# A change to a kernel

A Trainium2 kernel in Tile for eight cores. Each change is traced through the code before it is run; then its result is given, and at the end why.

## The inputs

From the reference program:

~~~python
kernel_name = 'mk_decoder_preln_d1_seqx_r4_003765'
~~~

The reference program's inputs, by name, type and shape, before any split over the cores:

~~~text
x: bfloat16 [4, 1024, 256]
ctx_2048: bfloat16 [4, 64, 512]
L0_attn_w_qkva: bfloat16 [256, 768]
L0_attn_gamma: bfloat16 [256]
L0_xattn_Wq: bfloat16 [256, 1024]
L0_xattn_Wkv: bfloat16 [512, 2048]
L0_xattn_null_kv: bfloat16 [2, 64]
L0_xattn_Wout: bfloat16 [1024, 256]
L0_xattn_ln_scale: bfloat16 [256]
L0_xattn_ln_bias: bfloat16 [256]
L0_ffn_w_gate: bfloat16 [1024, 256]
L0_ffn_w_up: bfloat16 [1024, 256]
L0_ffn_w_down: bfloat16 [256, 1024]
~~~

## The kernel

This version passes the check below. Parts that the changes do not touch are left out, as marked.

~~~python
import concourse.bass as bass
import concourse.tile as tile
from concourse import mybir
from concourse.libnrt import PhysicalAddress, get_dma_mask_from_physical, logical_to_physical_core_id
ALU = mybir.AluOpType
ACTF = mybir.ActivationFunctionType
AX = mybir.AxisListType
ET = mybir.EngineType
BF = mybir.dt.bfloat16
F32 = mybir.dt.float32
F16 = mybir.dt.float16
ALL = ("core_a", "core_b", "hbm")
MAGIC = 12582912.0
def input_shard_spec():
    return {
        "x": (("core_a", "core_b"), None, None),
        "L0_xattn_Wq": (None, ALL),
        "L0_xattn_Wout": (ALL, None),
        "L0_ffn_w_gate": (ALL, None),
        "L0_ffn_w_up": (ALL, None),
        "L0_ffn_w_down": (None, ALL),
    }
def _peers(arm):
    base = arm.logical - arm.logical % 8
    def to(rank):
        ph = logical_to_physical_core_id(base + rank, arm.pa.node_id)
        pa = PhysicalAddress.from_phys(ph, node_id=arm.pa.node_id)
        mask = get_dma_mask_from_physical(arm.pa.phys, ph)
        return dict(pid=pa.pnc, routing_id=pa.rid, dma_engine_mask=mask)
    def frm(rank):
        ph = logical_to_physical_core_id(base + rank, arm.pa.node_id)
        return bin(get_dma_mask_from_physical(ph, arm.pa.phys)).count("1")
    return arm.logical % 8, to, frm
SIM_SAFE = 75.0
Q4_FLOOR = 1e-5 * (1e-5 ** 0.5)
def kernel(tc, ins, outs):
    nc = tc.nc
    V, S, G, T = nc.vector, nc.scalar, nc.gpsimd, nc.tensor
    x = ins["x"]
    def AP(k):
        t = ins[k]
        return t[tuple(slice(None) for _ in t.shape)]
    out = outs[0]
    GROUP = [list(range(8))]
# ... lines 45 to 48 left out
    ):
        def big(name, dt=F32, shape=None):
            return pp.tile(shape or [128, 1024], dt, name=name, tag="big", bufs=2)
        def sm(name, dt=F32, shape=None):
            return pp.tile(shape or [128, 512], dt, name=name, tag="sm", bufs=4)
        def ct(name, shape, dt):
            return cp.tile(shape, dt, name=name)
        xt = ct("xt", [128, 8, 256], BF)
        xsrc = x[0].rearrange("(t p) d -> p t d", p=128)
        nc.sync.dma_start(out=xt[:, 0:4], in_=xsrc[:, 0:4])
        S.dma_start(out=xt[:, 4:8], in_=xsrc[:, 4:8])
        ctx = ct("ctx", [128, 2, 512], BF)
        nc.sync.dma_start(out=ctx[:], in_=AP("ctx_2048").rearrange("(b2 b) k c -> (b k) b2 c", b=2))
        wq = ct("wq", [128, 2, 128], BF)
        nc.sync.dma_start(out=wq[:], in_=AP("L0_xattn_Wq").rearrange("(c p) n -> p c n", p=128))
        pid = nc.sync.partition_id()
        half = pid % 2
        wqkva = ct("wqkva", [128, 2, 3, 128], BF)
        wsrc = AP("L0_attn_w_qkva").rearrange("(c p) (g n) -> p c g n", p=128, g=3)
        for c in range(2):
            nc.sync.dma_start(out=wqkva[:, c], in_=wsrc[:, c, :, bass.ds(half * 128, 128)])
        wkv = ct("wkv", [128, 4, 2, 128], BF)
        kvsrc = AP("L0_xattn_Wkv").rearrange("(c p) (g n) -> p c g n", p=128, g=2)
        for g in range(2):
            nc.sync.dma_start(out=wkv[:, :, g, :], in_=kvsrc[:, :, g, bass.ds(pid * 128, 128)])
        gam = ct("gam", [128, 2], BF)
        nc.sync.dma_start(out=gam[:], in_=AP("L0_attn_gamma").rearrange("(c p) -> p c", p=128))
        wo = ct("wo", [128, 256], BF)
        nc.sync.dma_start(out=wo[:], in_=AP("L0_xattn_Wout"))
        nkv = ct("nkv", [128, 2], BF)
        nsrc = AP("L0_xattn_null_kv").rearrange("g d -> d g")
        for h2 in range(2):
            nc.sync.dma_start(out=nkv[h2 * 64:h2 * 64 + 64], in_=nsrc)
# ... lines 82 to 97 left out
        onesb = ct("onesb", [128, 128], BF)
        V.memset(onesb[:], 1.0)
        ident = ct("ident", [128, 128], BF)
        G.affine_select(out=ident[:], in_=onesb[:], pattern=[[-1, 128]], compare_op=ALU.is_equal, fill=0.0, base=0, channel_multiplier=1)
# ... lines 102 to 105 left out
        wst = ct("wst", [128, 4], F32)
        m1536 = ct("m1536", [128, 1], F32)
# ... lines 108 to 114 left out
        nkb = ct("nkb", [128, 2, 2], BF)
# ... lines 116 to 118 left out
        idenh = ct("idenh", [128, 128], F16)
# ... lines 120 to 122 left out
        for R in range(8):
            G.memset(hsel[0:64, R, 2 * R:2 * R + 1], 1.0)
            G.memset(hsel[64:128, R, 2 * R + 1:2 * R + 2], 1.0)
        esel = ct("esel", [16, 8, 128], BF)
        def warm(n):
            pwm = big("pwm", F32, [128, 512])
            for _ in range(n):
                T.matmul(pwm[:], lhsT=wrm[:, 0:128], rhs=wrm[:], start=True, stop=True)
        yT = ct("yT", [128, 2, 512], BF)
        av = ct("av", [128, 8, 520], BF)
        wsg = ct("wsg", [128, 8, 4], F32)
        fw = ct("fw", [128, 8, 768], BF)
        fin = ct("fin", [128, 4, 8, 256], BF)
        with tc.collective(
            replica_groups=GROUP,
            shared_outs=[yT[:], av[:], wsg[:], fw[:], fin[:]],
            sems=8,
        ) as cc:
            s_y, s_av, s_ws, s_fw, *s_fin = cc.sems
            mv1 = ct("mv1", [128, 8, 2], F32)
            r1 = ct("r1", [128, 8], F32)
            xnT = ct("xnT", [128, 2, 2, 512], BF)
            a_s = ct("a_sig", [128, 2, 512], F32)
            sc = ct("scan", [128, 2, 512], F32)
# ... lines 147 to 150 left out
            wom = ct("wom", [128, 1], F32)
            woc = ct("woc", [128, 256], BF)
            wqT = ct("wqT", [128, 2, 128], BF)
            snd = ct("snd", [128, 4, 2, 520], BF)
            tv = ct("tv", [128, 8], F32)
            def stat1(t):
                st = wp.tile([128, 6], F32, name="st1", bufs=4)
                V.bn_stats(st[:], xt[:, t])
                V.bn_aggr(mv1[:, t], st[:])
            def tvar(hf):
                h_ = slice(4 * hf, 4 * hf + 4)
                V.tensor_scalar(tv[:, h_], mv1[:, h_, 1], 1e-5, 1e-24 / 256.0, ALU.add, ALU.mult)
                V.tensor_tensor(tv[:, h_], tv[:, h_], mv1[:, h_, 1], ALU.max)
            def norm1(hf):
                px = sm("px", BF, [128, 2, 512])
                for t in range(4):
                    xn = wp.tile([128, 256], BF, name="xn", bufs=8)
                    tt = hf * 4 + t
                    V.tensor_scalar(xn[:], xt[:, tt], mv1[:, tt, 0:1], r1[:, tt:tt + 1], ALU.subtract, ALU.mult)
                    for c in range(2):
                        T.transpose(px[:, c, t * 128:(t + 1) * 128], xn[:, c * 128:(c + 1) * 128], ident[:])
                return px
            def evac1(hf, px):
                V.tensor_scalar(xnT[:, hf, 0], px[:, 0], gamf[:, 0:1], None, ALU.mult)
                S.mul(xnT[:, hf, 1], px[:, 1], gamf[:, 1:2])
            def proj(hf, g):
                d = sm("pqkv%d" % g)
                for c in range(2):
                    T.matmul(d[:], lhsT=wqkva[:, c, g], rhs=xnT[:, hf, c], start=(c == 0), stop=(c == 1))
                return d
            ALLE = {ET.PE, ET.Activation, ET.DVE, ET.Pool}
            with tc.manual_schedule(engines=ALLE):
                warm(10)
                sts = [wp.tile([128, 6], F32, name="st1", bufs=6) for _ in range(6)]
                for t in range(4):
                    V.bn_stats(sts[t][:], xt[:, t])
                for t in range(4):
                    V.bn_aggr(mv1[:, t], sts[t][:])
                s67 = ct("s67", [128, 2], F32)
                q67 = ct("q67", [128, 2], F32)
                n67 = ct("n67", [128, 2], F32)
                jx = ct("jx", [128, 256], BF)
                for i in range(2):
                    S.activation(jx[:], xt[:, 6 + i], ACTF.Identity, accum_out=s67[:, i:i + 1])
                S.mul(n67[:], s67[:], -1.0 / 256.0)
                S.mul(mv1[:, 6:8, 0], s67[:], 1.0 / 256.0)
                for i in range(2):
                    S.activation(jx[:], xt[:, 6 + i], ACTF.Square, bias=n67[:, i:i + 1], accum_out=q67[:, i:i + 1])
                S.mul(mv1[:, 6:8, 1], q67[:], 1.0 / 256.0)
                for t in (4, 5):
                    V.bn_stats(sts[t][:], xt[:, t])
                for t in (4, 5):
                    V.bn_aggr(mv1[:, t], sts[t][:])
                V.tensor_scalar(tv[:], mv1[:, :, 1], 1e-5, 1e-24 / 256.0, ALU.add, ALU.mult)
                V.tensor_tensor(tv[:], tv[:], mv1[:, :, 1], ALU.max)
                lv = ct("lv1", [128, 8], F32)
                S.activation(lv[:], tv[:], ACTF.Ln)
# ... lines 208 to 212 left out
                for c in range(4):
                    for b2 in range(2):
                        T.transpose(pc[:, c, b2 * 128:(b2 + 1) * 128], ctx[:, b2, c * 128:(c + 1) * 128], ident[:])
                S.copy(wqT[:], pw[:])
                S.activation(jx[:], wo[:], ACTF.Copy, accum_out=wos[:])
                S.preload_act_table_set("sigmoid_and_others")
                V.tensor_copy(ctxT[:], pc[:])
                G.tensor_scalar(wom[:], wos[:], -1.0 / 256.0, None, ALU.mult)
                G.tensor_scalar(woc[:], wo[:], wom[:], None, ALU.add)
                for h2 in range(2):
                    ps_ = slice(h2 * 64, h2 * 64 + 64)
                    G.tensor_scalar(nkb[ps_, 0, h2:h2 + 1], nkv[ps_, 0:1], 0.125, None, ALU.mult)
                    G.tensor_copy(nkb[ps_, 1, h2:h2 + 1], nkv[ps_, 1:2])
                warm(2)
                pk = big("pk", F32, [128, 2, 256])
                def kvmm(g):
                    for c in range(4):
                        T.matmul(pk[:, g], lhsT=wkv[:, c, g], rhs=ctxT[:, c], start=(c == 0), stop=(c == 3))
                def kvev(g, dst, scl):
                    for h2 in range(2):
                        ps_ = slice(h2 * 64, h2 * 64 + 64)
                        S.activation(dst[ps_, :, h2, :], pk[ps_, g].rearrange("p (b k) -> p b k", b=4), ACTF.Copy, scale=scl)
                pxs = [sm("px", BF, [128, 2, 512]) for _ in range(2)]
                def xn1(tt):
                    hf, t = tt // 4, tt % 4
                    xn = wp.tile([128, 256], BF, name="xn", bufs=8)
                    V.tensor_scalar(xn[:], xt[:, tt], mv1[:, tt, 0:1], r1[:, tt:tt + 1], ALU.subtract, ALU.mult)
                    for c in range(2):
                        T.transpose(pxs[hf][:, c, t * 128:(t + 1) * 128], xn[:, c * 128:(c + 1) * 128], ident[:])
                kvmm(0)
                for tt in range(4):
                    xn1(tt)
                kvmm(1)
                xn1(4)
                V.tensor_tensor(xnT[:, 0], pxs[0][:], gam[:].unsqueeze(2).to_broadcast([128, 2, 512]), ALU.mult)
                kvev(0, kb, 0.125)
                a0 = proj(0, 2)
                S.activation(a_s[:, 0], a0[:], ACTF.Sigmoid)
                kv0 = proj(0, 1)
                for tt in range(5, 8):
                    xn1(tt)
                V.tensor_tensor(xnT[:, 1], pxs[1][:], gam[:].unsqueeze(2).to_broadcast([128, 2, 512]), ALU.mult)
                V.tensor_tensor_scan(sc[:, 0], a_s[:, 0], kv0[:], 0.0, ALU.mult, ALU.add)
                a1 = proj(1, 2)
                S.activation(a_s[:, 1], a1[:], ACTF.Sigmoid)
                kvev(1, vb, 1.0)
                q0 = proj(0, 0)
# ... lines 260 to 291 left out
                for g in range(2):
                    for i in range(4):
                        T.transpose(pes[g][:, i], hsel[:, g * 4 + i], ident[:])
                    V.tensor_copy(esel[:, g * 4:g * 4 + 4], pes[g][:])
                cc.wait_inc(s_y, n_y.pop(), acquire=[yT[:]])
                warm(2)
                wfj = ct("wfj", [128, 256], BF)
                for m in range(3):
                    S.activation(wfj[:], wf[:, m], ACTF.Abs, accum_out=wsum[:, m:m + 1])
                sqA = ct("sqA", [128, 2, 4, 128], BF)
                S.activation(sqA[:], snd[:, :, 0, 0:256].rearrange("p b (c j) -> p c b j", c=2), ACTF.Square)
                sqN = ct("sqN", [128, 2, 2], BF)
                S.activation(sqN[:].rearrange("p c h -> p (c h)"), snd[:, 0, 0, 512:516], ACTF.Square)
                S.preload_act_table_set("natural_log_exp_and_others")
                x2 = ct("x2", [128, 4, 256], F32)
                x2b = ct("x2b", [128, 4, 256], F32)
                mv2 = ct("mv2", [128, 4, 2], F32)
                r2 = ct("r2", [128, 4], F32)
                x2T = ct("x2T", [128, 2, 512], BF)
                def norm2(u):
                    px2 = sm("px2", BF, [128, 2, 256])
                    for i in range(2):
                        t = 2 * u + i
                        x2n = wp.tile([128, 256], BF, name="x2n")
                        V.tensor_scalar(x2n[:], x2[:, t], mv2[:, t, 0:1], r2[:, t:t + 1], ALU.subtract, ALU.mult)
                        for c in range(2):
                            T.transpose(px2[:, c, i * 128:(i + 1) * 128], x2n[:, c * 128:(c + 1) * 128], ident[:])
                    S.copy(x2T[:, :, u * 256:(u + 1) * 256], px2[:])
                def sums():
                    wsp = sm("wsp", F32, [128, 4])
                    T.matmul(wsp[:], lhsT=ones[:], rhs=wsum[:], start=True, stop=True)
                    pnrm = big("pnrm", F32, [128, 1024])
                    for c in range(2):
                        T.matmul(pnrm[:, 0:512], lhsT=onesb[:], rhs=sqA[:, c].rearrange("p b j -> p (b j)"), start=(c == 0), stop=(c == 1))
                    for c in range(2):
                        T.matmul(pnrm[:, 512:514], lhsT=onesb[:], rhs=sqN[:, c], start=(c == 0), stop=(c == 1))
                    V.tensor_copy(wst[:, 0:3], wsp[:, 0:3])
                    V.tensor_reduce(wst[:, 3:4], pnrm[:, 0:514], axis=AX.X, op=ALU.max)
                    return cc.remote_dma_broadcast_einops(wsg[:], wst[:], remote_sem=s_ws, repeat="R p f -> S p R f")
                pys = []
                for u in range(2):
                    py = sm("py", BF, [128, 2, 256])
                    pys.append(py)
                    for i in range(2):
# ... lines 336 to 339 left out
                lvs = [wp.tile([128, 2], F32, name="lv2") for _ in range(2)]
                def stats2(u):
                    s2s = [wp.tile([128, 6], F32, name="st2") for _ in range(2)]
                    for i in range(2):
                        V.bn_stats(s2s[i][:], x2[:, 2 * u + i])
                    for i in range(2):
                        V.bn_aggr(mv2[:, 2 * u + i], s2s[i][:])
                    us = slice(2 * u, 2 * u + 2)
                    S.activation(lvs[u][:], mv2[:, us, 1], ACTF.Ln, bias=eps5[:])
                    S.activation(r2[:, us], lvs[u][:], ACTF.Exp, scale=-0.5)
                V.tensor_tensor(x2[:, 0:2], pys[0][:], xo[:, 0:2], ALU.add)
                stats2(0)
                V.tensor_tensor(x2[:, 2:4], pys[1][:], xo[:, 2:4], ALU.add)
                norm2(0)
                stats2(1)
                n_ws = sums()
                norm2(1)
                for t in range(4):
                    G.tensor_tensor(x2b[:, t], x2[:, t], lnbb[:], ALU.add)
                cc.wait_inc(s_av, n_av, acquire=[av[:]])
                cc.wait_inc(s_ws, n_ws, acquire=[wsg[:]])
                anul = ct("anul", [128, 2, 16], BF)
                for c in range(2):
                    V.tensor_copy(anul[:, c].rearrange("p (r n) -> p r n", r=8), av[:, :, 512 + 2 * c:514 + 2 * c])
                nsel = ct("nsel", [128, 2, 16], BF)
                for o in range(2):
                    V.tensor_copy(nsel[:, o].rearrange("p (r n) -> p r n", r=8), av[:, :, 516 + 2 * o:518 + 2 * o])
                nbad = ct("nbad", [128, 1], F32)
                V.tensor_reduce(nbad[:], wsg[:, :, 3:4].rearrange("p r f -> p f r"), axis=AX.X, op=ALU.max)
                wmean = ct("wmean", [128, 3], F32)
                V.tensor_reduce(wmean[:], wsg[:, :, 0:3].rearrange("p r f -> p f r"), axis=AX.X, op=ALU.add)
                bad = ct("bad", [128, 1], mybir.dt.int32)
                V.tensor_scalar(bad[:], nbad[:], (SIM_SAFE / 16.0) ** 2, None, ALU.is_gt)
                V.tensor_scalar(wmean[:], wmean[:], 1.0 / 262144.0, 1e-5, ALU.mult, ALU.max)
                wsc = ct("wsc", [128, 3], F32)
# ... lines 375 to 377 left out
                for m in range(3):
                    V.tensor_scalar(th[:, m], wf[:, m], wsc[:, m:m + 1], 1536.0, ALU.mult, ALU.add)
                V.tensor_scalar(th[:], th[:], -1536.0, 1.0, ALU.add, ALU.min)
                V.tensor_scalar(tb[:], th[:], -1.0, None, ALU.max)
                P = ct("P", [128, 8, 512], BF)
                Pn = ct("Pn", [16, 512], BF)
                vwn = ct("vwn", [16, 256], BF)
                H = [slice(0, 256), slice(256, 512)]
                for u in range(2):
                    for R4 in range(2):
                        pst = big("pst", F32, [128, 4, 256])
                        for i in range(4):
                            R = R4 * 4 + i
                            for c in range(2):
                                T.matmul(pst[:, i], lhsT=av[:, R, c * 128:(c + 1) * 128], rhs=x2T[:, c, H[u]], start=(c == 0), stop=(c == 1))
                        S.activation(P[:, R4 * 4:R4 * 4 + 4, H[u]], pst[:], ACTF.Exp)
                    pnt = sm("pnt", F32, [16, 256])
                    for c in range(2):
                        T.matmul(pnt[:], lhsT=anul[:, c], rhs=x2T[:, c, H[u]], start=(c == 0), stop=(c == 1))
                    S.activation(Pn[:, H[u]], pnt[:], ACTF.Exp)
                pvn = sm("pvn", BF, [16, 256])
                for o in range(2):
                    T.transpose(pvn[:, o * 128:(o + 1) * 128], nsel[:, o], ident[:])
                V.tensor_copy(vwn[:], pvn[:])
                with tc.If(nc.values_load(bad[0:1, 0:1], engines=[ET.PE, ET.DVE, ET.Activation], min_val=0, max_val=1) != 0, preferred_fallthrough_block=False):
                    mT = ct("mT", [16, 512], BF)
                    pmT = sm("pmT", BF, [16, 512])
                    for t in range(4):
# ... lines 406 to 412 left out
                        nmx = wp.tile([128, 16], F32, name="nmx")
                        V.tensor_reduce(nmx[:], ps[:].rearrange("p (h k) -> p h k", h=16), axis=AX.X, op=ALU.max, negate=True)
                        nmb = wp.tile([128, 16], BF, name="nmb")
# ... lines 416 to 418 left out
                    for u in range(2):
# ... lines 420 to 425 left out
                        for R4 in range(2):
                            pst = big("pst2", F32, [128, 4, 256])
                            for i in range(4):
                                R = R4 * 4 + i
# ... lines 430 to 434 left out
                def denom(u):
                    pz = sm("pz", F32, [16, 256])
                    for R in range(8):
                        T.matmul(pz[:], lhsT=hsel[:, R], rhs=P[:, R, H[u]], start=(R == 0), stop=False)
                    T.matmul(pz[:], lhsT=ident[0:16, 0:16], rhs=Pn[:, H[u]], start=False, stop=True)
                    lz = wp.tile([16, 256], F32, name="lz")
                    S.activation(lz[:], pz[:], ACTF.Ln)
                    S.activation(rT[:, H[u]], lz[:], ACTF.Exp, scale=-1.0)
                def bcast(u, R4):
                    pb = big("pb", F32, [128, 4, 256])
                    for i in range(4):
                        T.matmul(pb[:, i], lhsT=esel[:, R4 * 4 + i], rhs=rT[:, H[u]], start=True, stop=True)
                    V.tensor_tensor(P[:, R4 * 4:R4 * 4 + 4, H[u]], P[:, R4 * 4:R4 * 4 + 4, H[u]], pb[:], ALU.mult)
                denom(0)
                fsnd = ct("fsnd", [128, 768], BF)
                pt = sm("pt", BF, [128, 768])
                for m in range(3):
                    for c in range(2):
                        T.transpose(pt[:, (m * 2 + c) * 128:(m * 2 + c + 1) * 128], tb[:, m, c * 128:(c + 1) * 128], ident[:])
                V.tensor_copy(fsnd[:], pt[:])
                n_fw = cc.remote_dma_broadcast_einops(fw[:], fsnd[:], remote_sem=s_fw, repeat="R p f -> S p R f")
                cc.wait_inc(s_fw, n_fw, acquire=[fw[:]])
                denom(1)
                S.preload_act_table_set("silu_and_others")
                V.tensor_tensor(Pn[:, H[0]], Pn[:, H[0]], rT[:, H[0]], ALU.mult)
                bcast(0, 0)
                bcast(0, 1)
                bcast(1, 0)
                x3 = ct("x3", [128, 4, 256], F32)
                res = ct("res", [128, 4, 256], BF)
                gu = ct("gu", [128, 4, 2], F32)
                gd = ct("gd", [128, 4, 1], F32)
                fl = ct("fl", [128, 4, 1], F32)
# ... lines 468 to 477 left out
                pos = {}
                def oproj(u):
                    po = sm("po", F32, [128, 2, 256])
                    pos[u] = po
                    for i in range(2):
                        t = 2 * u + i
                        tsl = slice(t * 128, (t + 1) * 128)
                        for R in range(8):
                            T.matmul(po[:, i], lhsT=P[:, R, tsl], rhs=av[:, R, 256:512], start=(R == 0), stop=False)
                        T.matmul(po[:, i], lhsT=Pn[:, tsl], rhs=vwn[:], start=False, stop=True)
                def ln3(u):
                    us = slice(2 * u, 2 * u + 2)
                    for i in range(2):
                        jk = wp.tile([128, 256], BF, name="jk")
                        S.activation(jk[:], pos[u][:, i], ACTF.Square, accum_out=ssq[:, 2 * u + i:2 * u + i + 1])
                    G.tensor_scalar(ssq[:, us], ssq[:, us], 1.0 / 256.0, 1e-6, ALU.mult, ALU.add)
                    G.tensor_tensor(r3[:, us], ssq[:, us], nh[:].to_broadcast([128, 2]), ALU.pow)
                    t1s = [wp.tile([128, 256], F32, name="t1") for _ in range(2)]
                    for i in range(2):
                        t = 2 * u + i
                        V.scalar_tensor_tensor(t1s[i][:], pos[u][:, i], r3[:, t:t + 1], lnsb[:], ALU.mult, ALU.mult)
                    for i in range(2):
                        t = 2 * u + i
                        V.tensor_tensor_reduce(x3[:, t], t1s[i][:], x2b[:, t], 1.0, 0.0, ALU.add, ALU.add, sx[:, t:t + 1])
                    V.tensor_scalar(nm[:, us], sx[:, us], -1.0 / 256.0, None, ALU.mult)
                xcs = {}
                def centre(u):
                    xc = wp.tile([128, 2, 256], F32, name="xc")
                    xcs[u] = xc
                    for i in range(2):
                        S.activation(xc[:, i], x3[:, 2 * u + i], ACTF.Identity, bias=nm[:, 2 * u + i:2 * u + i + 1])
                def sqx(u):
                    us = slice(2 * u, 2 * u + 2)
                    for i in range(2):
                        t = 2 * u + i
                        jk = wp.tile([128, 256], BF, name="jk")
                        S.activation(jk[:], xcs[u][:, i], ACTF.Square, accum_out=vs[:, t:t + 1])
                    G.tensor_scalar(vs[:, us], vs[:, us], 1.0 / 256.0, 1e-5, ALU.mult, ALU.add)
                    G.tensor_tensor(r4[:, us], vs[:, us], nh[:].to_broadcast([128, 2]), ALU.pow)
                    G.tensor_tensor(am[:, us], mx[:, us], r4[:, us], ALU.mult)
                xis = {}
                def quant(u):
                    us = slice(2 * u, 2 * u + 2)
                    V.tensor_reduce(mx[:, us], xcs[u][:], axis=AX.X, op=ALU.max, apply_absolute_value=True)
                    V.tensor_scalar(s1[:, us], mx[:, us], 1.0 / 127.0, Q4_FLOOR / 127.0, ALU.mult, ALU.max)
                    V.reciprocal(s1[:, us], s1[:, us])
                    for i in range(2):
                        xi = wp.tile([128, 256], F16, name="xi", bufs=4)
                        V.tensor_scalar(xi[:], xcs[u][:, i], s1[:, 2 * u + i:2 * u + i + 1], 1536.0, ALU.mult, ALU.add)
                        xis[2 * u + i] = xi
                def scales(u):
                    us = slice(2 * u, 2 * u + 2)
                    V.tensor_scalar(am[:, us], am[:, us], 1e-5, 1.0 / 127.0, ALU.max, ALU.mult)
                    for i in range(2):
                        t = 2 * u + i
                        V.tensor_scalar(gu[:, t], wmean[:, 0:2], am[:, t:t + 1], None, ALU.mult)
                    V.reciprocal(fl[:, us], gu[:, us, 1:2])
                    V.tensor_scalar(fl[:, us], fl[:, us], 1e-5 / 127.0, None, ALU.mult)
                    V.tensor_scalar(gd[:, us], gu[:, us, 1:2], wmean[:, 2:3], None, ALU.mult)
                def xit(u):
                    pxi = sm("pxi", F16, [128, 2, 256])
                    for i in range(2):
                        for c in range(2):
                            T.transpose(pxi[:, c, i * 128:(i + 1) * 128], xis[2 * u + i][:, c * 128:(c + 1) * 128], idenh[:])
                    S.activation(xiT[:, :, H[u]], pxi[:], ACTF.Identity, bias=m1536[:])
                hs, ss, his, hiTs = {}, {}, {}, {}
                def gate_up(t):
                    pg, pu = big("pg"), big("pu")
                    for m, dst in ((0, pg), (1, pu)):
                        for q in range(2):
                            for c in range(2):
                                o0 = m * 256 + c * 128
                                T.matmul(dst[:, q * 512:(q + 1) * 512], lhsT=xiT[:, c, t * 128:(t + 1) * 128], rhs=fw[:, q * 4:q * 4 + 4, o0:o0 + 128], start=(c == 0), stop=(c == 1))
                    sg = wp.tile([128, 1024], F32, name="sg")
                    S.activation(sg[:], pg[:], ACTF.Silu, scale=gu[:, t, 0:1])
                    h = wp.tile([128, 1024], F32, name="h")
                    hs[t] = h
                    V.tensor_tensor(h[:], sg[:], pu[:], ALU.mult)
                    hm = wp.tile([128, 1], F32, name="hm")
                    V.tensor_reduce(hm[:], h[:], axis=AX.X, op=ALU.max, apply_absolute_value=True)
                    si = wp.tile([128, 1], F32, name="si", bufs=4)
                    V.tensor_scalar(si[:], hm[:], 1.0 / 127.0, fl[:, t], ALU.mult, ALU.max)
                    s2 = wp.tile([128, 1], F32, name="s2", bufs=4)
                    V.reciprocal(s2[:], si[:])
                    dq = wp.tile([128, 1], F32, name="dq", bufs=4)
                    V.tensor_scalar(dq[:], si[:], gd[:, t], None, ALU.mult)
                    ss[t] = (s2, dq)
                def quant_h(t):
                    hi = wp.tile([128, 1024], F16, name="hi")
                    his[t] = hi
                    S.activation(hi[:], hs[t][:], ACTF.Copy, scale=ss[t][0][:], bias=1536.0)
                def trans_h(t):
                    ph = sm("ph", F16, [128, 8, 128])
                    hiT = wp.tile([128, 8, 128], BF, name="hiT")
                    hiTs[t] = hiT
                    for R in range(8):
                        T.transpose(ph[:, R], his[t][:, R * 128:(R + 1) * 128], idenh[:])
                    S.activation(hiT[:], ph[:], ACTF.Identity, bias=m1536[:])
                def down(t):
                    pd = sm("pd", F32, [128, 256])
                    for R in range(8):
                        T.matmul(pd[:], lhsT=hiTs[t][:, R], rhs=fw[:, R, 512:768], start=(R == 0), stop=(R == 7))
                    V.scalar_tensor_tensor(res[:, t], pd[:], ss[t][1][:], x3[:, t], ALU.mult, ALU.add)
                oproj(0)
                bcast(1, 1)
                V.tensor_tensor(Pn[:, H[1]], Pn[:, H[1]], rT[:, H[1]], ALU.mult)
                ln3(0)
                oproj(1)
                centre(0)
                quant(0)
                sqx(0)
                xit(0)
                ln3(1)
                scales(0)
                centre(1)
                quant(1)
                gate_up(0)
                sqx(1)
                xit(1)
                scales(1)
                quant_h(0)
                gate_up(1)
                trans_h(0)
                down(0)
                quant_h(1)
                gate_up(2)
                trans_h(1)
                down(1)
                quant_h(2)
                gate_up(3)
                trans_h(2)
                down(2)
                quant_h(3)
                trans_h(3)
                down(3)
            ov = out.rearrange("b (h t p) d -> p t (b h) d", p=128, h=2)
            for arm in tc.SwitchCoreId([ET.Pool, ET.SP], n=128):
                rank, to, frm = _peers(arm)
                if rank != 0:
                    for t in range(4):
                        cc.remote_dma(fin[:, t, rank], res[:, t], remote_sem=s_fin[t], **to(0))
                else:
                    cc.wait_entry_barrier(synchronizes=[])
                    for t in range(4):
                        nc.sync.dma_start(out=ov[:, t, 0], in_=res[:, t])
                        cc.wait_inc(s_fin[t], sum(frm(r) for r in range(1, 8)), acquire=[fin[:, t]])
                        nc.sync.dma_start(out=ov[:, t, 1:8], in_=fin[:, t, 1:8])
~~~

## The check

Each version is built for the chip and then run in the instruction-level simulator with its race detector on. The run must end, and the outputs must be finite and agree with the reference within bounds. A version can fail by a data race, a semaphore race, a deadlock, NaN or inf, wrong values, a read of memory that it has not written, or a refusal by the build. The simulator fills memory that was never written with NaN and refuses most reads of bytes that still belong to an earlier tile. Tile gives a tile its slot at its first write; tiles of one tag take their slots in the order in which the code first writes them, while other ready work may be reordered; a deadlock over slots is found when the kernel is built.

## Change 1, to the kernel above

~~~diff
--- before.py
+++ after.py
@@ -61,6 +61,8 @@
         nc.sync.dma_start(out=ctx[:], in_=AP("ctx_2048").rearrange("(b2 b) k c -> (b k) b2 c", b=2))
         wq = ct("wq", [128, 2, 128], BF)
         nc.sync.dma_start(out=wq[:], in_=AP("L0_xattn_Wq").rearrange("(c p) n -> p c n", p=128))
+        gam = ct("gam", [128, 2], BF)
+        nc.sync.dma_start(out=gam[:], in_=AP("L0_attn_gamma").rearrange("(c p) -> p c", p=128))
         pid = nc.sync.partition_id()
         half = pid % 2
         wqkva = ct("wqkva", [128, 2, 3, 128], BF)
@@ -71,8 +73,6 @@
         kvsrc = AP("L0_xattn_Wkv").rearrange("(c p) (g n) -> p c g n", p=128, g=2)
         for g in range(2):
             nc.sync.dma_start(out=wkv[:, :, g, :], in_=kvsrc[:, :, g, bass.ds(pid * 128, 128)])
-        gam = ct("gam", [128, 2], BF)
-        nc.sync.dma_start(out=gam[:], in_=AP("L0_attn_gamma").rearrange("(c p) -> p c", p=128))
         wo = ct("wo", [128, 256], BF)
         nc.sync.dma_start(out=wo[:], in_=AP("L0_xattn_Wout"))
         nkv = ct("nkv", [128, 2], BF)
@@ -124,21 +124,23 @@
             G.memset(hsel[0:64, R, 2 * R:2 * R + 1], 1.0)
             G.memset(hsel[64:128, R, 2 * R + 1:2 * R + 2], 1.0)
         esel = ct("esel", [16, 8, 128], BF)
-        def warm(n):
-            pwm = big("pwm", F32, [128, 512])
+        def warm(n, where=None):
+            pwm = (where or big)("pwm", F32, [128, 512])
             for _ in range(n):
                 T.matmul(pwm[:], lhsT=wrm[:, 0:128], rhs=wrm[:], start=True, stop=True)
         yT = ct("yT", [128, 2, 512], BF)
         av = ct("av", [128, 8, 520], BF)
         wsg = ct("wsg", [128, 8, 4], F32)
+        nbg = ct("nbg", [128, 8, 1], F32)
+        nst = ct("nst", [128, 1], F32)
         fw = ct("fw", [128, 8, 768], BF)
         fin = ct("fin", [128, 4, 8, 256], BF)
         with tc.collective(
             replica_groups=GROUP,
-            shared_outs=[yT[:], av[:], wsg[:], fw[:], fin[:]],
-            sems=8,
+            shared_outs=[yT[:], av[:], wsg[:], nbg[:], fw[:], fin[:]],
+            sems=9,
         ) as cc:
-            s_y, s_av, s_ws, s_fw, *s_fin = cc.sems
+            s_y, s_av, s_ws, s_nb, s_fw, *s_fin = cc.sems
             mv1 = ct("mv1", [128, 8, 2], F32)
             r1 = ct("r1", [128, 8], F32)
             xnT = ct("xnT", [128, 2, 2, 512], BF)
@@ -153,53 +155,32 @@
             wqT = ct("wqT", [128, 2, 128], BF)
             snd = ct("snd", [128, 4, 2, 520], BF)
             tv = ct("tv", [128, 8], F32)
-            def stat1(t):
-                st = wp.tile([128, 6], F32, name="st1", bufs=4)
-                V.bn_stats(st[:], xt[:, t])
-                V.bn_aggr(mv1[:, t], st[:])
-            def tvar(hf):
-                h_ = slice(4 * hf, 4 * hf + 4)
-                V.tensor_scalar(tv[:, h_], mv1[:, h_, 1], 1e-5, 1e-24 / 256.0, ALU.add, ALU.mult)
-                V.tensor_tensor(tv[:, h_], tv[:, h_], mv1[:, h_, 1], ALU.max)
-            def norm1(hf):
-                px = sm("px", BF, [128, 2, 512])
-                for t in range(4):
-                    xn = wp.tile([128, 256], BF, name="xn", bufs=8)
-                    tt = hf * 4 + t
-                    V.tensor_scalar(xn[:], xt[:, tt], mv1[:, tt, 0:1], r1[:, tt:tt + 1], ALU.subtract, ALU.mult)
-                    for c in range(2):
-                        T.transpose(px[:, c, t * 128:(t + 1) * 128], xn[:, c * 128:(c + 1) * 128], ident[:])
-                return px
-            def evac1(hf, px):
-                V.tensor_scalar(xnT[:, hf, 0], px[:, 0], gamf[:, 0:1], None, ALU.mult)
-                S.mul(xnT[:, hf, 1], px[:, 1], gamf[:, 1:2])
             def proj(hf, g):
                 d = sm("pqkv%d" % g)
                 for c in range(2):
-                    T.matmul(d[:], lhsT=wqkva[:, c, g], rhs=xnT[:, hf, c], start=(c == 0), stop=(c == 1))
+                    T.matmul(d[:], lhsT=wg[:, c, g], rhs=xnT[:, hf, c], start=(c == 0), stop=(c == 1))
                 return d
             ALLE = {ET.PE, ET.Activation, ET.DVE, ET.Pool}
             with tc.manual_schedule(engines=ALLE):
                 warm(10)
-                sts = [wp.tile([128, 6], F32, name="st1", bufs=6) for _ in range(6)]
-                for t in range(4):
-                    V.bn_stats(sts[t][:], xt[:, t])
-                for t in range(4):
-                    V.bn_aggr(mv1[:, t], sts[t][:])
+                G.tensor_copy(gamf[:], gam[:])
+                wg = ct("wg", [128, 2, 3, 128], BF)
+                for c in range(2):
+                    G.tensor_scalar(wg[:, c], wqkva[:, c], gamf[:, c:c + 1], None, ALU.mult)
+                sts = {t: wp.tile([128, 6], F32, name="st1", bufs=6) for t in (0, 1, 2, 4, 5, 6)}
                 s67 = ct("s67", [128, 2], F32)
                 q67 = ct("q67", [128, 2], F32)
                 n67 = ct("n67", [128, 2], F32)
                 jx = ct("jx", [128, 256], BF)
-                for i in range(2):
-                    S.activation(jx[:], xt[:, 6 + i], ACTF.Identity, accum_out=s67[:, i:i + 1])
-                S.mul(n67[:], s67[:], -1.0 / 256.0)
-                S.mul(mv1[:, 6:8, 0], s67[:], 1.0 / 256.0)
-                for i in range(2):
-                    S.activation(jx[:], xt[:, 6 + i], ACTF.Square, bias=n67[:, i:i + 1], accum_out=q67[:, i:i + 1])
-                S.mul(mv1[:, 6:8, 1], q67[:], 1.0 / 256.0)
-                for t in (4, 5):
+                for i, t in enumerate((3, 7)):
+                    S.activation(jx[:], xt[:, t], ACTF.Identity, accum_out=s67[:, i:i + 1])
+                    S.mul(n67[:, i:i + 1], s67[:, i:i + 1], -1.0 / 256.0)
+                    S.mul(mv1[:, t, 0:1], s67[:, i:i + 1], 1.0 / 256.0)
+                    S.activation(jx[:], xt[:, t], ACTF.Square, bias=n67[:, i:i + 1], accum_out=q67[:, i:i + 1])
+                    S.mul(mv1[:, t, 1:2], q67[:, i:i + 1], 1.0 / 256.0)
+                for t in sts:
                     V.bn_stats(sts[t][:], xt[:, t])
-                for t in (4, 5):
+                for t in sts:
                     V.bn_aggr(mv1[:, t], sts[t][:])
                 V.tensor_scalar(tv[:], mv1[:, :, 1], 1e-5, 1e-24 / 256.0, ALU.add, ALU.mult)
                 V.tensor_tensor(tv[:], tv[:], mv1[:, :, 1], ALU.max)
@@ -214,7 +195,6 @@
                     for b2 in range(2):
                         T.transpose(pc[:, c, b2 * 128:(b2 + 1) * 128], ctx[:, b2, c * 128:(c + 1) * 128], ident[:])
                 S.copy(wqT[:], pw[:])
-                S.activation(jx[:], wo[:], ACTF.Copy, accum_out=wos[:])
                 S.preload_act_table_set("sigmoid_and_others")
                 V.tensor_copy(ctxT[:], pc[:])
                 G.tensor_scalar(wom[:], wos[:], -1.0 / 256.0, None, ALU.mult)
@@ -244,14 +224,15 @@
                     xn1(tt)
                 kvmm(1)
                 xn1(4)
-                V.tensor_tensor(xnT[:, 0], pxs[0][:], gam[:].unsqueeze(2).to_broadcast([128, 2, 512]), ALU.mult)
+                V.tensor_copy(xnT[:, 0], pxs[0][:])
                 kvev(0, kb, 0.125)
+                S.activation(jx[:], wo[:], ACTF.Copy, accum_out=wos[:])
                 a0 = proj(0, 2)
                 S.activation(a_s[:, 0], a0[:], ACTF.Sigmoid)
                 kv0 = proj(0, 1)
                 for tt in range(5, 8):
                     xn1(tt)
-                V.tensor_tensor(xnT[:, 1], pxs[1][:], gam[:].unsqueeze(2).to_broadcast([128, 2, 512]), ALU.mult)
+                V.tensor_copy(xnT[:, 1], pxs[1][:])
                 V.tensor_tensor_scan(sc[:, 0], a_s[:, 0], kv0[:], 0.0, ALU.mult, ALU.add)
                 a1 = proj(1, 2)
                 S.activation(a_s[:, 1], a1[:], ACTF.Sigmoid)
@@ -295,14 +276,12 @@
                     V.tensor_copy(esel[:, g * 4:g * 4 + 4], pes[g][:])
                 cc.wait_inc(s_y, n_y.pop(), acquire=[yT[:]])
                 warm(2)
+                S.preload_act_table_set("natural_log_exp_and_others")
                 wfj = ct("wfj", [128, 256], BF)
                 for m in range(3):
                     S.activation(wfj[:], wf[:, m], ACTF.Abs, accum_out=wsum[:, m:m + 1])
                 sqA = ct("sqA", [128, 2, 4, 128], BF)
-                S.activation(sqA[:], snd[:, :, 0, 0:256].rearrange("p b (c j) -> p c b j", c=2), ACTF.Square)
                 sqN = ct("sqN", [128, 2, 2], BF)
-                S.activation(sqN[:].rearrange("p c h -> p (c h)"), snd[:, 0, 0, 512:516], ACTF.Square)
-                S.preload_act_table_set("natural_log_exp_and_others")
                 x2 = ct("x2", [128, 4, 256], F32)
                 x2b = ct("x2b", [128, 4, 256], F32)
                 mv2 = ct("mv2", [128, 4, 2], F32)
@@ -320,14 +299,23 @@
                 def sums():
                     wsp = sm("wsp", F32, [128, 4])
                     T.matmul(wsp[:], lhsT=ones[:], rhs=wsum[:], start=True, stop=True)
-                    pnrm = big("pnrm", F32, [128, 1024])
+                    V.tensor_copy(wst[:], wsp[:])
+                    return cc.remote_dma_broadcast_einops(wsg[:], wst[:], remote_sem=s_ws, repeat="R p f -> S p R f")
+                def bound():
+                    S.activation(sqA[:], snd[:, :, 0, 0:256].rearrange("p b (c j) -> p c b j", c=2), ACTF.Square)
+                    S.activation(sqN[:].rearrange("p c h -> p (c h)"), snd[:, 0, 0, 512:516], ACTF.Square)
+                def bound2():
+                    pnrm = sm("pnrm", F32, [128, 512])
                     for c in range(2):
-                        T.matmul(pnrm[:, 0:512], lhsT=onesb[:], rhs=sqA[:, c].rearrange("p b j -> p (b j)"), start=(c == 0), stop=(c == 1))
+                        T.matmul(pnrm[:], lhsT=onesb[:], rhs=sqA[:, c].rearrange("p b j -> p (b j)"), start=(c == 0), stop=(c == 1))
+                    pnr2 = sm("pnr2", F32, [128, 2])
                     for c in range(2):
-                        T.matmul(pnrm[:, 512:514], lhsT=onesb[:], rhs=sqN[:, c], start=(c == 0), stop=(c == 1))
-                    V.tensor_copy(wst[:, 0:3], wsp[:, 0:3])
-                    V.tensor_reduce(wst[:, 3:4], pnrm[:, 0:514], axis=AX.X, op=ALU.max)
-                    return cc.remote_dma_broadcast_einops(wsg[:], wst[:], remote_sem=s_ws, repeat="R p f -> S p R f")
+                        T.matmul(pnr2[:], lhsT=onesb[:], rhs=sqN[:, c], start=(c == 0), stop=(c == 1))
+                    n3 = ct("n3", [128, 3], F32)
+                    V.tensor_copy(n3[:, 1:3], pnr2[:])
+                    V.tensor_reduce(n3[:, 0:1], pnrm[:], axis=AX.X, op=ALU.max)
+                    V.tensor_reduce(nst[:], n3[:], axis=AX.X, op=ALU.max)
+                    return cc.remote_dma_broadcast_einops(nbg[:], nst[:], remote_sem=s_nb, repeat="R p f -> S p R f")
                 pys = []
                 for u in range(2):
                     py = sm("py", BF, [128, 2, 256])
@@ -348,16 +336,30 @@
                     S.activation(lvs[u][:], mv2[:, us, 1], ACTF.Ln, bias=eps5[:])
                     S.activation(r2[:, us], lvs[u][:], ACTF.Exp, scale=-0.5)
                 V.tensor_tensor(x2[:, 0:2], pys[0][:], xo[:, 0:2], ALU.add)
+                n_ws = sums()
                 stats2(0)
+                bound()
                 V.tensor_tensor(x2[:, 2:4], pys[1][:], xo[:, 2:4], ALU.add)
                 norm2(0)
+                cc.wait_inc(s_av, n_av, acquire=[av[:]])
+                P = ct("P", [128, 8, 512], BF)
+                H = [slice(0, 256), slice(256, 512)]
+                def sims(u, R4):
+                    pst = big("pst", F32, [128, 4, 256])
+                    for i in range(4):
+                        R = R4 * 4 + i
+                        for c in range(2):
+                            T.matmul(pst[:, i], lhsT=av[:, R, c * 128:(c + 1) * 128], rhs=x2T[:, c, H[u]], start=(c == 0), stop=(c == 1))
+                    S.activation(P[:, R4 * 4:R4 * 4 + 4, H[u]], pst[:], ACTF.Exp)
                 stats2(1)
-                n_ws = sums()
+                sims(0, 0)
                 norm2(1)
+                n_nb = bound2()
+                sims(0, 1)
                 for t in range(4):
                     G.tensor_tensor(x2b[:, t], x2[:, t], lnbb[:], ALU.add)
-                cc.wait_inc(s_av, n_av, acquire=[av[:]])
                 cc.wait_inc(s_ws, n_ws, acquire=[wsg[:]])
+                cc.wait_inc(s_nb, n_nb, acquire=[nbg[:]])
                 anul = ct("anul", [128, 2, 16], BF)
                 for c in range(2):
                     V.tensor_copy(anul[:, c].rearrange("p (r n) -> p r n", r=8), av[:, :, 512 + 2 * c:514 + 2 * c])
@@ -365,7 +367,7 @@
                 for o in range(2):
                     V.tensor_copy(nsel[:, o].rearrange("p (r n) -> p r n", r=8), av[:, :, 516 + 2 * o:518 + 2 * o])
                 nbad = ct("nbad", [128, 1], F32)
-                V.tensor_reduce(nbad[:], wsg[:, :, 3:4].rearrange("p r f -> p f r"), axis=AX.X, op=ALU.max)
+                V.tensor_reduce(nbad[:], nbg[:].rearrange("p r f -> p f r"), axis=AX.X, op=ALU.max)
                 wmean = ct("wmean", [128, 3], F32)
                 V.tensor_reduce(wmean[:], wsg[:, :, 0:3].rearrange("p r f -> p f r"), axis=AX.X, op=ALU.add)
                 bad = ct("bad", [128, 1], mybir.dt.int32)
@@ -379,18 +381,11 @@
                     V.tensor_scalar(th[:, m], wf[:, m], wsc[:, m:m + 1], 1536.0, ALU.mult, ALU.add)
                 V.tensor_scalar(th[:], th[:], -1536.0, 1.0, ALU.add, ALU.min)
                 V.tensor_scalar(tb[:], th[:], -1.0, None, ALU.max)
-                P = ct("P", [128, 8, 512], BF)
                 Pn = ct("Pn", [16, 512], BF)
                 vwn = ct("vwn", [16, 256], BF)
-                H = [slice(0, 256), slice(256, 512)]
+                sims(1, 0)
+                sims(1, 1)
                 for u in range(2):
-                    for R4 in range(2):
-                        pst = big("pst", F32, [128, 4, 256])
-                        for i in range(4):
-                            R = R4 * 4 + i
-                            for c in range(2):
-                                T.matmul(pst[:, i], lhsT=av[:, R, c * 128:(c + 1) * 128], rhs=x2T[:, c, H[u]], start=(c == 0), stop=(c == 1))
-                        S.activation(P[:, R4 * 4:R4 * 4 + 4, H[u]], pst[:], ACTF.Exp)
                     pnt = sm("pnt", F32, [16, 256])
                     for c in range(2):
                         T.matmul(pnt[:], lhsT=anul[:, c], rhs=x2T[:, c, H[u]], start=(c == 0), stop=(c == 1))
@@ -446,6 +441,8 @@
                         T.matmul(pb[:, i], lhsT=esel[:, R4 * 4 + i], rhs=rT[:, H[u]], start=True, stop=True)
                     V.tensor_tensor(P[:, R4 * 4:R4 * 4 + 4, H[u]], P[:, R4 * 4:R4 * 4 + 4, H[u]], pb[:], ALU.mult)
                 denom(0)
+                denom(1)
+                S.preload_act_table_set("silu_and_others")
                 fsnd = ct("fsnd", [128, 768], BF)
                 pt = sm("pt", BF, [128, 768])
                 for m in range(3):
@@ -454,12 +451,11 @@
                 V.tensor_copy(fsnd[:], pt[:])
                 n_fw = cc.remote_dma_broadcast_einops(fw[:], fsnd[:], remote_sem=s_fw, repeat="R p f -> S p R f")
                 cc.wait_inc(s_fw, n_fw, acquire=[fw[:]])
-                denom(1)
-                S.preload_act_table_set("silu_and_others")
                 V.tensor_tensor(Pn[:, H[0]], Pn[:, H[0]], rT[:, H[0]], ALU.mult)
                 bcast(0, 0)
                 bcast(0, 1)
                 bcast(1, 0)
+                warm(2, sm)
                 x3 = ct("x3", [128, 4, 256], F32)
                 res = ct("res", [128, 4, 256], BF)
                 gu = ct("gu", [128, 4, 2], F32)
@@ -540,19 +536,22 @@
                         for c in range(2):
                             T.transpose(pxi[:, c, i * 128:(i + 1) * 128], xis[2 * u + i][:, c * 128:(c + 1) * 128], idenh[:])
                     S.activation(xiT[:, :, H[u]], pxi[:], ACTF.Identity, bias=m1536[:])
-                hs, ss, his, hiTs = {}, {}, {}, {}
-                def gate_up(t):
-                    pg, pu = big("pg"), big("pu")
-                    for m, dst in ((0, pg), (1, pu)):
-                        for q in range(2):
-                            for c in range(2):
-                                o0 = m * 256 + c * 128
-                                T.matmul(dst[:, q * 512:(q + 1) * 512], lhsT=xiT[:, c, t * 128:(t + 1) * 128], rhs=fw[:, q * 4:q * 4 + 4, o0:o0 + 128], start=(c == 0), stop=(c == 1))
+                hs, ss, his, hiTs, pgs, pus, sgs = {}, {}, {}, {}, {}, {}, {}
+                def proj_mm(t, m):
+                    dst = big("pgu")
+                    (pgs, pus)[m][t] = dst
+                    for q in range(2):
+                        for c in range(2):
+                            o0 = m * 256 + c * 128
+                            T.matmul(dst[:, q * 512:(q + 1) * 512], lhsT=xiT[:, c, t * 128:(t + 1) * 128], rhs=fw[:, q * 4:q * 4 + 4, o0:o0 + 128], start=(c == 0), stop=(c == 1))
+                def silu(t):
                     sg = wp.tile([128, 1024], F32, name="sg")
-                    S.activation(sg[:], pg[:], ACTF.Silu, scale=gu[:, t, 0:1])
-                    h = wp.tile([128, 1024], F32, name="h")
+                    sgs[t] = sg
+                    S.activation(sg[:], pgs[t][:], ACTF.Silu, scale=gu[:, t, 0:1])
+                def hmul(t):
+                    h = wp.tile([128, 1024], F32, name="h", bufs=3)
                     hs[t] = h
-                    V.tensor_tensor(h[:], sg[:], pu[:], ALU.mult)
+                    V.tensor_tensor(h[:], sgs[t][:], pus[t][:], ALU.mult)
                     hm = wp.tile([128, 1], F32, name="hm")
                     V.tensor_reduce(hm[:], h[:], axis=AX.X, op=ALU.max, apply_absolute_value=True)
                     si = wp.tile([128, 1], F32, name="si", bufs=4)
@@ -566,50 +565,76 @@
                     hi = wp.tile([128, 1024], F16, name="hi")
                     his[t] = hi
                     S.activation(hi[:], hs[t][:], ACTF.Copy, scale=ss[t][0][:], bias=1536.0)
+                phs = {}
                 def trans_h(t):
                     ph = sm("ph", F16, [128, 8, 128])
+                    phs[t] = ph
+                    for R in range(8):
+                        T.transpose(ph[:, R], his[t][:, R * 128:(R + 1) * 128], idenh[:])
+                def evac_h(t):
                     hiT = wp.tile([128, 8, 128], BF, name="hiT")
                     hiTs[t] = hiT
-                    for R in range(8):
-                        T.transpose(ph[:, R], his[t][:, R * 128:(R + 1) * 128], idenh[:])
-                    S.activation(hiT[:], ph[:], ACTF.Identity, bias=m1536[:])
+                    S.activation(hiT[:], phs[t][:], ACTF.Identity, bias=m1536[:])
                 def down(t):
                     pd = sm("pd", F32, [128, 256])
                     for R in range(8):
                         T.matmul(pd[:], lhsT=hiTs[t][:, R], rhs=fw[:, R, 512:768], start=(R == 0), stop=(R == 7))
-                    V.scalar_tensor_tensor(res[:, t], pd[:], ss[t][1][:], x3[:, t], ALU.mult, ALU.add)
+                    pds[t] = pd
+                def resid(t):
+                    V.scalar_tensor_tensor(res[:, t], pds[t][:], ss[t][1][:], x3[:, t], ALU.mult, ALU.add)
+                pds = {}
                 oproj(0)
                 bcast(1, 1)
                 V.tensor_tensor(Pn[:, H[1]], Pn[:, H[1]], rT[:, H[1]], ALU.mult)
+                oproj(1)
                 ln3(0)
-                oproj(1)
                 centre(0)
                 quant(0)
                 sqx(0)
                 xit(0)
                 ln3(1)
                 scales(0)
+                proj_mm(0, 0)
+                proj_mm(0, 1)
                 centre(1)
+                silu(0)
                 quant(1)
-                gate_up(0)
+                xit(1)
                 sqx(1)
-                xit(1)
+                hmul(0)
                 scales(1)
+                proj_mm(1, 0)
+                silu(1)
                 quant_h(0)
-                gate_up(1)
+                proj_mm(1, 1)
+                hmul(1)
+                proj_mm(2, 0)
                 trans_h(0)
+                silu(2)
+                evac_h(0)
+                proj_mm(2, 1)
                 down(0)
                 quant_h(1)
-                gate_up(2)
+                hmul(2)
+                resid(0)
+                proj_mm(3, 0)
                 trans_h(1)
+                silu(3)
+                evac_h(1)
+                proj_mm(3, 1)
                 down(1)
                 quant_h(2)
-                gate_up(3)
+                hmul(3)
+                resid(1)
                 trans_h(2)
+                evac_h(2)
+                quant_h(3)
                 down(2)
-                quant_h(3)
                 trans_h(3)
+                evac_h(3)
+                resid(2)
                 down(3)
+                resid(3)
             ov = out.rearrange("b (h t p) d -> p t (b h) d", p=128, h=2)
             for arm in tc.SwitchCoreId([ET.Pool, ET.SP], n=128):
                 rank, to, frm = _peers(arm)
~~~

### Trace

**Step 1. Hunks in order.**
- The `gam` load moves ahead of the `wqkva` and `wkv` loads.
- `warm` takes an optional pool function. New tiles are `nbg` and `nst`, `shared_outs` gains `nbg`, and `sems` goes from 8 to 9 with `s_nb`.
- `stat1`, `tvar`, `norm1` and `evac1` are deleted. `proj` reads `wg` in place of `wqkva`.
- Statistics of tiles 3 and 7 go to ScalarE, and the other six to VectorE. `gamf` and `wg` are written on GpSimd.
- `S.activation(jx[:], wo[:], ACTF.Copy, accum_out=wos[:])` leaves its place before the sigmoid preload and reappears after `kvev(0, kb, 0.125)`.
- The gamma multiplies into `xnT` become copies.
- `sqA` and `sqN` move into `bound`. `sums` loses the norm part, which goes to `bound2` with `pnrm`, `pnr2` (tag sm), `n3` and a second broadcast.
- `sims` (tag big) is pulled forward and the `s_av` wait moves up. `nbad` reads `nbg`.
- `denom(1)` and the silu preload move ahead of the `fw` exchange. `warm(2, sm)` is added.
- `gate_up` splits into `proj_mm`, `silu` and `hmul`. `trans_h` and `down` split off `evac_h` and `resid`, and the tail is reordered.

**Step 2. Gamma and the projection weights.** Is `gamf` written before `wg` reads it? `G.tensor_copy(gamf[:], gam[:])` precedes the loop, and `gam` is filled by its DMA. The loop runs c=0 and c=1. Each trip reads `wqkva[:, c]`, shape [128, 3, 128], with the per-partition scalar `gamf[:, c:c + 1]`, and writes `wg[:, c]`. All operands are in SBUF, so the Trainium skill's ban on GpSimd touching PSUM is respected. `proj` is only defined earlier and is first called after `wg` exists. Scaling row (c, p) of the weights by gamma equals scaling row (c, p) of `xnT`, apart from rounding. The allocation of `gamf` is in left-out lines.

**Step 3. Statistics.** The keys of `sts` are 0, 1, 2, 4, 5, 6, giving six tiles under `bufs=6`. ScalarE covers 3 and 7. On the trip i=0, t=3, it writes `s67[:, 0:1]`, then `n67[:, 0:1]`, `mv1[:, 3, 0:1]`, `q67[:, 0:1]` and `mv1[:, 3, 1:2]`. On i=1 it does the same for 7. Every column of `mv1` therefore has a writer before `V.tensor_scalar(tv[:], mv1[:, :, 1], ...)`.

**Step 4. The moved row sum of `wo`.** Which lines read `wos`, and where do they stand against the new write? After the change the order of the text is:
- `S.copy(wqT[:], pw[:])`
- `S.preload_act_table_set("sigmoid_and_others")`
- `V.tensor_copy(ctxT[:], pc[:])`
- `G.tensor_scalar(wom[:], wos[:], -1.0 / 256.0, None, ALU.mult)`
- `G.tensor_scalar(woc[:], wo[:], wom[:], None, ALU.add)`
- the `nkb` writes, `warm(2)`, `kvmm(0)`, `xn1(0..3)`, `kvmm(1)`, `xn1(4)`, the `xnT` copy, `kvev(0, kb, 0.125)`
- `S.activation(jx[:], wo[:], ACTF.Copy, accum_out=wos[:])`

The reader on GpSimd now stands before the writer on ScalarE, and the reader's lines are unchanged context. Dependencies come from the access history in the order the code is traced. When the `wom` instruction is traced, the only printed writer of `wos` has not been traced, so no read-after-write edge can point to it. The later ScalarE write instead gets a write-after-read edge on the GpSimd read, which fixes the wrong order.

**Step 5. Could another write close it?** No other printed line writes `wos`. The accumulator output above is its sole visible writer, and the block runs once, so no earlier iteration leaves a value. The declaration is not printed, and an unseen memset cannot be assumed. With no write, the 128 fp32 values behind `wos[:]` are uninitialised, NaN in the simulator. The read happens on every schedule: GpSimd follows the manual order, and the edge just described holds the writer back. If bytes had been initialised by something unseen, `wom` would lack the mean of `wo`, `woc` would be uncentred and values would differ; that is the weaker reading.

**Step 6. Semaphores.** `s_y, s_av, s_ws, s_nb, s_fw` are five names, and `*s_fin` takes the other four of nine. `s_fin[t]` is indexed at 0..3, so the count fits. `s_nb` has one broadcast in `bound2` and one wait with `n_nb`, apart from `s_ws`. `nbg` is acquired before the `nbad` reduction, and its [128, 8, 1] view becomes one value after the max over eight ranks.

**Step 7. Norm bound.** `sums` copies all four columns of `wsp`; the matmul already read all four columns of `wsum`, whose column 3 is set, if at all, in left-out lines. `pnrm` is 512 fp32, exactly one 2 KiB bank. `pnr2` is its own tile. `n3` column 0 comes from the reduction and columns 1:3 from the copy, so the final max reads three written columns. `bound` precedes `bound2`, so `sqA` and `sqN` are written.

**Step 8. Early `sims`.** `sims(0, 0)` reads `x2T` columns 0:256, written by `norm2(0)`, and `av` after its wait. `sims(1, 0)` comes after `norm2(1)`. Each `pst` holds 1024 fp32 over two banks, and the Exp that frees it directly follows its matmuls.

**Step 9. Tail slots.** Tag big has two slots. `proj_mm(0, 0)` and `proj_mm(0, 1)` fill them. `proj_mm(1, 0)` needs `silu(0)`, which is earlier on ScalarE; `proj_mm(1, 1)` needs `hmul(0)`, earlier on VectorE. In the middle, `proj_mm(2, 0)` follows `silu(1)` and `proj_mm(2, 1)` follows `hmul(1)`. Last, `proj_mm(3, 0)` follows `silu(2)` and `proj_mm(3, 1)` follows `hmul(2)`. `h` has three slots, and `hmul(3)` reuses that of `quant_h(0)`, already issued. Among sm tiles, `ph` and `pd` alternate over four slots with `evac_h` and `resid` close behind. No cycle appears.

**Step 10. Weighing.** Most moved reads still have a writer above them; `wos` does not. That fault is met early, before the first exchange, on every core and every schedule. NaN in `wom` and `woc` would be its consequence, so the read of unwritten memory comes first. A slot bound only at first write might instead make the builder object or lock, which is a smaller possibility. The forecast is a failure by reading `wos` before anything has written it.

Verdict before the run: it reads memory that it has not written, or goes out of bounds (chance of passing: 4 in 100).

### Result

The version read memory that it had not written, or went out of bounds.

~~~text
concourse.bass_interp.WorkerFailure: Worker process crashed during simulation: 1 (exit code 1), 2 (exit code 1), 3 (exit code 1), 4 (exit code 1), 5 (exit code 1), 6 (exit code 1), 7 (exit code 1), 8 (exit code 1)
Worker 1 raised RuntimeError: Attempt to read data for sbuf tensor wos_198 (id: 48) accessed memory that's uninitialized
(The other workers' errors are in this exception's `raised`, and on stderr.)
~~~

## Trying a fix

Steps 4 and 5 found this fault. Worker 1's "wos_198 (id: 48)" is the tile read by the `wom` line on GpSimd, above its only printed writer. A repair can put `wom` and `woc` after the moved `accum_out=wos[:]` line, which keeps the later row sum that the change wanted.

~~~diff
--- before.py
+++ after.py
@@ -198,6 +198,4 @@
                 S.preload_act_table_set("sigmoid_and_others")
                 V.tensor_copy(ctxT[:], pc[:])
-                G.tensor_scalar(wom[:], wos[:], -1.0 / 256.0, None, ALU.mult)
-                G.tensor_scalar(woc[:], wo[:], wom[:], None, ALU.add)
                 for h2 in range(2):
                     ps_ = slice(h2 * 64, h2 * 64 + 64)
@@ -228,4 +226,6 @@
                 kvev(0, kb, 0.125)
                 S.activation(jx[:], wo[:], ACTF.Copy, accum_out=wos[:])
+                G.tensor_scalar(wom[:], wos[:], -1.0 / 256.0, None, ALU.mult)
+                G.tensor_scalar(woc[:], wo[:], wom[:], None, ALU.add)
                 a0 = proj(0, 2)
                 S.activation(a_s[:, 0], a0[:], ACTF.Sigmoid)
~~~

The row sum is now traced before `wom`, and `wom` before `woc`, so each read gets an edge to its writer. GpSimd waits later, behind `kvev(0, kb, 0.125)`, whose printed inputs need nothing that GpSimd issues after `wom`; no cycle appears. The readers of `woc` are likely in the left-out lines after `q0`. The main remaining risk is a second fault, such as a wrong value in the reordered later parts, that the early crash hid. Chance of passing: 85 in 100.

The patched version passed the check.

The run confirms that filling `wos` before `wom` reads it is enough to pass, and that the early crash hid no second fault that the check can find; the patched version was not run on a chip. The patch cures the fault and keeps the later row sum. It gives up the early start of `wom` and `woc` on GpSimd. Moving the `accum_out=wos[:]` line back would also serve, but undoes that part. That the readers of `woc` come later was a guess at left-out lines; the pass supports it, since an earlier reader would have read unwritten bytes.

## Why change 1 failed

A read depends only on the writes traced before it; a write traced later can only be ordered after that read. The rule comes from the tracking of accesses in the order of the code, and the failed and passing runs bear it out. Before the change, the row sum stood above the sigmoid preload and so above its reader, which gave GpSimd a write to wait for.

A chip would be harmed: it would take whatever bytes lay in `wos` and add a wrong mean term in `woc` (not run).

The trace in hindsight. The forecast was right. Steps 4 and 5 decided it, and both hold. Step 5's open doubt, an unseen memset of `wos` in the left-out lines, is settled by the message: the bytes read had not been written. Step 10's smaller possibility, that the builder would object or lock, is settled too, since simulation began. Steps 2 and 7 left the allocation of `gamf` and column 3 of `wsum` to unprinted lines; the patched version keeps both uses and passed. Its pass also bears out steps 6 to 9.

To carry over. When a change moves an instruction that fills a buffer, through `accum_out=` or as its plain output, check that every reader that needs its value, on any engine, still comes after it in the traced code, since a reader placed earlier gets no dependency on it.
